# A change to a kernel

A Trainium2 kernel in raw Bass. Each change is traced through the code before it is run; then its result is given, and at the end why.

## The inputs

The reference program's inputs, by name, type and shape:

~~~text
r_dense_features: float32 [2048, 128]
ids: int32 [2048, 26]
tbl_0: float32 [1250, 128]
tbl_1: float32 [1250, 128]
tbl_2: float32 [1000, 128]
tbl_3: float32 [125000, 128]
tbl_4: float32 [12500, 128]
tbl_5: float32 [1000, 128]
tbl_6: float32 [1250, 128]
tbl_7: float32 [1250, 128]
tbl_8: float32 [12500, 128]
tbl_9: float32 [1250, 128]
tbl_10: float32 [1000, 128]
tbl_11: float32 [1250, 128]
tbl_12: float32 [1000, 128]
tbl_13: float32 [1000, 128]
tbl_14: float32 [1000, 128]
tbl_15: float32 [1000, 128]
tbl_16: float32 [1250, 128]
tbl_17: float32 [1250, 128]
tbl_18: float32 [12500, 128]
tbl_19: float32 [1000, 128]
tbl_20: float32 [1250, 128]
tbl_21: float32 [12500, 128]
tbl_22: float32 [1250, 128]
tbl_23: float32 [1000, 128]
tbl_24: float32 [12500, 128]
tbl_25: float32 [1000, 128]
W_top1: float32 [607, 512]
b_top1: float32 [512]
W_top2: float32 [512, 256]
b_top2: float32 [256]
W_top3: float32 [256, 1]
~~~

## The kernel

This version passes the check below. Lines that stand in the diff are not repeated here, as marked.

~~~python
from contextlib import ExitStack
import concourse.bass as bass
from concourse import mybir
F32 = mybir.dt.float32
F32R = mybir.dt.float32r
I32 = mybir.dt.int32
U32 = mybir.dt.uint32
ALU = mybir.AluOpType
ACT = mybir.ActivationFunctionType
P = 128
LOOKUP_TABLES = [2, 5, 10, 12, 13, 14]
def build(nc, aps, out):
    ids = aps["ids"]
    B, NTAB = ids.shape
    D = aps["r_dense_features"].shape[1]
    assert D == P
    F = NTAB + 1
    H1 = aps["W_top1"].shape[1]
    H2 = aps["W_top2"].shape[1]
# ... lines 20 to 27 stand in the diff
    NG = len(GATHER_TABLES)
    ROWS_PER_PART = aps[f"tbl_{LOOKUP_TABLES[0]}"].shape[0] // 125
    VP = 125
    KT = ROWS_PER_PART
    assert all(aps[f"tbl_{f}"].shape[0] == VP * KT for f in LOOKUP_TABLES)
    QUAD = 4
    QW = 32
    NA = F - 1
    GROUPS_STEP = 8
    STEPS = HALF // QUAD // GROUPS_STEP
    PER_BANK = 4
    K_PAIR = [(k, min(P, PAIRS - k)) for k in range(0, PAIRS, P)]
    T_BANKS = 8
    A_OF = [range(NA * b // T_BANKS, NA * (b + 1) // T_BANKS) for b in range(T_BANKS)]
# ... lines 42 to 104 stand in the diff
            n = 1
            while i + n < len(slots) and slots[i + n] - slots[i + n - 1] == slots[min(i + 1, len(slots) - 1)] - slots[i]:
                n += 1
            yield i, slots[i], (slots[i + 1] - slots[i] if n > 1 else 1), n
            i += n
    with ExitStack() as ctx:
        def sb(name, shape, dt=F32):
            return ctx.enter_context(nc.sbuf_tensor(name, shape, dt))
        def sem(name):
            return ctx.enter_context(nc.semaphore(name))
        ident = sb("ident", [P, P])
        ident_r = sb("ident_r", [P, P], F32R)
        ids_t = sb("ids_t", [NTAB, B - HALF], F32R)
        ids_tile = sb("ids_tile", [P, 4, NTAB], I32)
        vrow_i = sb("vrow_i", [VP, KT], I32)
        vrow = sb("vrow", [VP, KT])
        table_hi = sb("table_hi", [VP, NL, KT, D], F32R)
        table_lo = sb("table_lo", [VP, NL, KT, D], F32R)
        onehot = sb("onehot", [VP, 2, KT, HALF], F32R)
# ... lines 124 to 133 stand in the diff
        w3 = sb("w3", [P, H2 // P])
# ... lines 135 to 151 stand in the diff
        rows_landed = [sem(f"rows_landed{q}") for q in range(2)]
        dense_landed = [sem(f"dense_landed{q}") for q in range(2)]
# ... lines 154 to 160 stand in the diff
        hi_ready = sem("hi_ready")
        lo_ready = sem("lo_ready")
        w1_ready = sem("w1_ready")
        filled_ids = sem("filled_ids")
        filled_rows = sem("filled_rows")
        looked_up = sem("looked_up")
        filled_mlp = sem("filled_mlp")
        emptied = sem("emptied")
        idb_ready = sem("idb_ready")
        onehot_ready = sem("onehot_ready")
        gram_ready = sem("gram_ready")
        gram_act = sem("gram_act")
        gram_dve = sem("gram_dve")
        dense_kept = sem("dense_kept")
        y_stored = sem("y_stored")
# ... lines 176 to 203 stand in the diff
            sp.dma_start(w1_dense[:], W1[0:D, :]).then_inc(weights_landed, 16)
            sp.dma_start(w1_again[:], W1[D + PAIRS:2 * D + PAIRS, :]).then_inc(weights_landed, 16)
            for k, (k0, w) in enumerate(K_PAIR):
                sp.dma_start(w1_pair[0:w, k, :], W1[D + k0:D + k0 + w, :]).then_inc(weights_landed, 16)
            sp.dma_start(w2[:], W2.rearrange("(k p) n -> p k n", p=P)).then_inc(weights_landed, 16)
            with nc.allow_non_contiguous_dma(reason="biases and W3: a few hundred single values, once"):
# ... lines 210 to 321 stand in the diff
                    pe.wait_ge(weights_landed, 16 * N_WEIGHTS)
                    pe.wait_ge(emptied, after)
                ps = claim(start)
                cols = slice(n * P, (n + 1) * P)
                pe.matmul(ps[:, 0:ncol], w1_dense[:, cols], dense_mlp[:, 0:ncol], start=True, stop=False)
                for k, (k0, w) in enumerate(K_PAIR):
                    last = pe.matmul(ps[:, 0:ncol], w1_pair[0:w, k, cols], pairs_t[0:w, k, 0:ncol], start=False,
                                     stop=(k == len(K_PAIR) - 1))
                last.then_inc(filled_mlp, 1)
            def layer2(start, after, ncol, n):
                if n == 0:
                    pe.wait_ge(emptied, after)
                ps = claim(start)
                for k in range(H1 // P):
                    last = pe.matmul(ps[:, 0:ncol], w2[:, k, n * P:(n + 1) * P], h1[:, k, 0:ncol], start=(k == 0),
                                     stop=(k == H1 // P - 1))
                last.then_inc(filled_mlp, 1)
            def layer3(start, after, ncol):
                pe.wait_ge(emptied, after)
                ps = claim(start)
                for k in range(H2 // P):
# ... lines 343 to 371 stand in the diff
                            after = start + use[0]
                    elif stage == "layer2":
                        layer2(start, after, ncol, *arg)
                        if arg[0] == H2 // P - 1:
                            after = start + use[0]
                    elif stage == "layer3":
                        layer3(start, after, ncol)
            def transpose_ids(t, n):
                ps = claim(0)
                for i in range(n):
                    last = pe.transpose(ps[0:NTAB, i * P:(i + 1) * P], ids_f[:, t + i, :], ident[:])
# ... lines 383 to 411 stand in the diff
            mlp_use = [0]
            def bank(start):
                n = use[0]
                use[0] += 1
                return ring[:, bank_of(start, n), :]
# ... lines 417 to 439 stand in the diff
                act.wait_ge(emptied, start + use[0])
                act.copy(dense_mlp[:, 0:QUAD * ni].rearrange("d (j i) -> d j i", j=QUAD),
                         dense_t[:].rearrange("d (j i) -> d j i", j=QUAD)[:, :, i0:i0 + ni]).then_inc(dense_kept, 1)
            def mlp_bank(start, mlp0):
# ... lines 444 to 562 stand in the diff
        + ["W_top1", "b_top1", "W_top2", "b_top2", "W_top3"])
def kernel(**inputs):
    import numpy as np
    import concourse.bacc as bacc
    from concourse import mybir as mb
    from concourse.bass_utils import run_bass_kernel_spmd
    nc = bacc.Bacc("TRN2", target_bir_lowering=False, num_devices=1)
    arrays, aps = {}, {}
    for name in _INS:
        a = np.ascontiguousarray(inputs[name])
        arrays[f"in_{name}"] = a
        aps[name] = nc.dram_tensor(f"in_{name}", a.shape, mb.dt.from_np(a.dtype), kind="ExternalInput").ap()
    shape, dtype = _OUTS[0]
    out = nc.dram_tensor("out_y", shape, mb.dt.from_np(np.dtype(dtype)), kind="ExternalOutput").ap()
    build(nc, aps, out)
    r = run_bass_kernel_spmd(nc, [arrays], core_ids=[0])
    return r.results[0]["out_y"]
~~~

## The check

Each version is built for the chip and then run in the instruction-level simulator with its race detector on. The run must end, and the outputs must be finite and agree with the reference within bounds. A version can fail by a data race, a semaphore race, a deadlock, NaN or inf, wrong values, a read of memory that it has not written, or a refusal by the build. The simulator fills memory that was never written with NaN and refuses most reads of bytes that still belong to an earlier tile. The race detector takes semaphore waits and drains, with what follows from them, as order. Queue order serves between TensorE's matmuls and transposes, except in the row-tile case below; on another engine it does not order a compute instruction's write after an earlier compute instruction's read, whatever the distance. It also counts as data races, when nothing orders them, two engines on one PSUM bank and 32-partition quadrant, reads included; two matmuls from different row tiles of one tiling mode into one bank and quadrant; and two Pool instructions in which different Q7 cores both read or both write the same 16 partitions, the cores being counted from each operand's start partition. A wait on an engine's compute instruction covers its earlier compute instructions. Most reads of SBUF or PSUM bytes last written under another tensor's name are refused, padding included.

## Change 1, to the kernel above

~~~diff
--- before.py
+++ after.py
@@ -20,8 +20,8 @@
     PAIRS = F * (F - 1) // 2
     TILE = P
     HALF = 2 * TILE
-    CHUNK = 2 * HALF
-    NCHUNK = B // CHUNK
+    ROUND = 2 * HALF
+    NROUND = B // ROUND - 1
     NTILE = B // TILE
     NL = len(LOOKUP_TABLES)
     GATHER_TABLES = [f for f in range(NTAB) if f not in LOOKUP_TABLES]
@@ -42,63 +42,69 @@
     PAIR0 = [F * a - a * (a + 1) // 2 for a in range(F)]
     FEAT = [0] + [f + 1 for f in GATHER_TABLES]
     XGROUPS = [[0]] + [list(range(g, min(g + 4, len(FEAT)))) for g in range(1, len(FEAT), 4)]
+    RING = 3
     USES_X = len(XGROUPS)
     USES_MLP = T_BANKS + len(K_PAIR) + H1 // P + H2 // P + 1
-    USES_FIRST = 4 * USES_X + 2 * NL
-    USES_MIDDLE = USES_FIRST + USES_MLP
-    BASE = NTILE // 4 + NL + 1 + USES_X
-    assert USES_MIDDLE % 2 == 0 and NL <= STEPS and B % CHUNK == 0
+    USES_START = NTILE // 4 + NL + 1 + USES_X + 2 * USES_X + NL
+    USES_ROUND = 4 * USES_X + 2 * NL + USES_MLP
+    assert USES_ROUND % RING == 0 and NL <= STEPS and B % ROUND == 0 and NTILE % 4 == 0
+    NRAW = NL // 2
+    SPLIT_ORDER = [*range(NRAW, NL), *range(NRAW)]
     ROW_GROUPS_OF = [range(USES_X * i // (STEPS // 2), USES_X * (i + 1) // (STEPS // 2)) for i in range(STEPS // 2)]
-    FIRST, MIDDLE, LAST, END = range(4)
-    PIECES = {
-        FIRST: {},
-        MIDDLE: {(0, 1): ("layer1", 0), (0, 3): ("layer1", 1), (1, 1): ("layer1", 2), (1, 3): ("layer1", 3),
-                 (2, 1): ("layer2", 0), (2, 3): ("layer2", 1), (3, 1): ("layer3",)},
-        LAST: {(0, 0): ("layer1", 0), (0, 1): ("layer1", 1), (0, 2): ("layer1", 2), (0, 3): ("layer1", 3),
-               (1, 0): ("layer2", 0), (1, 1): ("layer2", 1), (1, 2): ("layer3",),
-               (2, 0): ("layer1", 0), (2, 1): ("layer1", 1), (2, 2): ("layer1", 2), (2, 3): ("layer1", 3),
-               (3, 0): ("layer2", 0), (3, 1): ("layer2", 1), (3, 2): ("layer3",)},
-    }
+    EARLY_ROWS_OF = [range(0) if m < NRAW else range(USES_X * (m - NRAW) // (NL - NRAW), USES_X * (m - NRAW + 1) // (NL - NRAW))
+                     for m in range(NL)]
+    START, FIRST, MIDDLE, LAST, END = range(5)
+    TILES = {START: (2, 3), FIRST: (0, 1, 2, 3), MIDDLE: (0, 1, 2, 3), LAST: (0, 1)}
+    BATCH = {FIRST: (0, P // 2), MIDDLE: (0, P), LAST: (0, P), END: (P // 2, P // 2)}
+    PIECES = {(0, 1): ("layer1", 0), (0, 3): ("layer1", 1), (1, 1): ("layer1", 2), (1, 3): ("layer1", 3),
+              (2, 1): ("layer2", 0), (2, 3): ("layer2", 1), (3, 1): ("layer3",)}
+    LAST_PIECES = {(0, 0): ("layer1", 0), (0, 1): ("layer1", 1), (0, 2): ("layer1", 2), (0, 3): ("layer1", 3),
+                   (1, 0): ("layer2", 0), (1, 1): ("layer2", 1), (1, 2): ("layer3",)}
     def stages(kind):
         if kind == END:
-            yield "dense", P // 2, P // 2
-            yield "pairs", (1, P // 2, P // 2)
+            yield "dense", *BATCH[END]
+            for b in range(T_BANKS):
+                yield "unblock", *BATCH[END], b
+            for k in range(len(K_PAIR)):
+                yield "pairs", *BATCH[END], k
             for n in range(H1 // P):
                 yield "layer1", n
             for n in range(H2 // P):
                 yield "layer2", n
             yield ("layer3",)
             return
-        for t in range(4):
+        looks = kind != LAST
+        for t in TILES[kind]:
             h, q = divmod(t, 2)
-            looks = kind != LAST or h == 0
-            if t == 0 and kind != FIRST:
-                yield "pairs", (1, 0, P)
-            if t == 2 and kind == LAST:
-                yield "dense", 0, P // 2
-                yield "pairs", (0, 0, P // 2)
-            if t == 3 and kind != LAST:
-                yield "dense", 0, P
             if looks and q == 0:
                 yield "spread", h, 0
+            if t == 0:
+                for b in range(T_BANKS):
+                    yield "unblock", *BATCH[kind], b
+            if t == 3:
+                yield "dense", *BATCH[kind + 1 if kind != MIDDLE else MIDDLE]
             for i in range(STEPS // 2):
                 s = q * (STEPS // 2) + i
                 yield "products", h, s
+                if t == 0 and i == 0:
+                    yield "pairs", *BATCH[kind], 0
                 if looks and s < NL:
-                    if s + 1 < NL:
-                        yield "spread", h, s + 1
                     yield "lookup", h, s
-                if t < 3 or kind != LAST:
+                if t == 0 and i == 0:
+                    yield "pairs", *BATCH[kind], 1
+                if looks or t == 0:
                     for g in ROW_GROUPS_OF[i]:
                         yield "rows", t + 1, g
-                if (t, i) in PIECES[kind]:
-                    yield PIECES[kind][t, i]
-    def ring_start(c):
-        return BASE if isinstance(c, int) and c == 0 else c * USES_MIDDLE + BASE + USES_FIRST - USES_MIDDLE
+                if t == 0 and i == 0:
+                    yield "pairs", *BATCH[kind], 2
+                if kind != START and (t, i) in (PIECES if looks else LAST_PIECES):
+                    yield (PIECES if looks else LAST_PIECES)[t, i]
+    def ring_start(r):
+        return r * USES_ROUND + USES_START
     def bank_of(start, n):
-        return ((BASE + USES_FIRST if not isinstance(start, int) else start) + n) % 2
-    def mlp_start(c):
-        return 0 if isinstance(c, int) and c == 0 else c * USES_MLP - USES_MLP
+        return ((USES_START if not isinstance(start, int) else start) + n) % RING
+    def mlp_start(r):
+        return r * USES_MLP
     def runs(slots):
         i = 0
         while i < len(slots):
@@ -124,10 +130,10 @@
         rows = sb("rows", [P, 2, 1 + NG, D])
         XT = [sb(f"xt{h}", [D, HALF, QW]) for h in range(2)]
         A = sb("A", [P, NA, P])
-        pairs_or_h1 = sb("pairs_or_h1", [P, max(QUAD * PAIRS, H1 // P * CHUNK)])
-        pairs_t_or_h2 = sb("pairs_t_or_h2", [P, max(len(K_PAIR), H2 // P) * CHUNK])
-        dense_t = sb("dense_t", [D, CHUNK])
-        dense_mlp = sb("dense_mlp", [D, CHUNK])
+        pairs_or_h1 = sb("pairs_or_h1", [P, max(QUAD * PAIRS, H1 // P * ROUND)])
+        pairs_t_or_h2 = sb("pairs_t_or_h2", [P, max(len(K_PAIR), H2 // P) * ROUND])
+        dense_t = sb("dense_t", [D, ROUND])
+        dense_mlp = sb("dense_mlp", [D, ROUND])
         w1_dense = sb("w1_dense", [D, H1])
         w1_pair = sb("w1_pair", [P, len(K_PAIR), H1])
         w2 = sb("w2", [P, H1 // P, H2])
@@ -135,17 +141,17 @@
         b1 = sb("b1", [P, H1 // P])
         b2 = sb("b2", [P, H2 // P])
         pairs = pairs_or_h1[:, 0:QUAD * PAIRS].rearrange("p (j x) -> p j x", j=QUAD)
-        h1 = pairs_or_h1[:, 0:H1 // P * CHUNK].rearrange("p (n s) -> p n s", s=CHUNK)
-        pairs_t = pairs_t_or_h2[:, 0:len(K_PAIR) * CHUNK].rearrange("p (k s) -> p k s", s=CHUNK)
-        h2 = pairs_t_or_h2[:, 0:H2 // P * CHUNK].rearrange("p (n s) -> p n s", s=CHUNK)
-        y_row = pairs_t_or_h2[0:1, H2 // P * CHUNK:(H2 // P + 1) * CHUNK]
+        h1 = pairs_or_h1[:, 0:H1 // P * ROUND].rearrange("p (n s) -> p n s", s=ROUND)
+        pairs_t = pairs_t_or_h2[:, 0:len(K_PAIR) * ROUND].rearrange("p (k s) -> p k s", s=ROUND)
+        h2 = pairs_t_or_h2[:, 0:H2 // P * ROUND].rearrange("p (n s) -> p n s", s=ROUND)
+        y_row = pairs_t_or_h2[0:1, H2 // P * ROUND:(H2 // P + 1) * ROUND]
         early = XT[1][:].rearrange("d s f -> d (s f)")
         raw = early[0:VP, 0:NL * KT * D].rearrange("p (u k d) -> p u k d", u=NL, k=KT)
         ids_all = dense_t[:, 0:NTILE * NTAB].bitcast(I32).rearrange("p (t f) -> p t f", f=NTAB)
         w1_again = early[:, NL * KT * D:NL * KT * D + H1]
         ids_f = early[:, NL * KT * D + H1:NL * KT * D + H1 + NTILE * NTAB].rearrange("p (t f) -> p t f", f=NTAB)
-        ring = ctx.enter_context(nc.psum_tensor("ring", [P, 2, 512], F32))
-        idb = ctx.enter_context(nc.psum_tensor("idb", [P, 2, 512], F32))
+        ring = ctx.enter_context(nc.psum_tensor("ring", [P, RING, 512], F32))
+        idb = ctx.enter_context(nc.psum_tensor("idb", [P, HALF], F32))
         gram = ctx.enter_context(nc.psum_tensor("gram", [P, 2, 2, 512], F32))
         ids_landed = sem("ids_landed")
         ids_slot = [sem(f"ids_slot{t}") for t in range(4)]
@@ -154,7 +160,8 @@
         weights_landed = sem("weights_landed")
         raw_landed = [sem(f"raw_landed{u}") for u in range(NL)]
         const_ready = sem("const_ready")
-        cleared = sem("cleared")
+        a_cleared = sem("a_cleared")
+        xt1_free = sem("xt1_free")
         ids_f_ready = sem("ids_f_ready")
         ident_r_ready = sem("ident_r_ready")
         vrow_ready = sem("vrow_ready")
@@ -176,28 +183,29 @@
         tiles_begun = sem("tiles_begun")
         block = ctx.enter_context(nc.Block())
         def product_views(h, s, j):
-            g0 = (h * STEPS + s) * GROUPS_STEP
+            g0 = ((1 - h) * STEPS + s) * GROUPS_STEP
             dst = A[QW * j:QW * j + F, :, g0:g0 + GROUPS_STEP].rearrange("b a (u g) -> b u g a", g=PER_BANK)
             src = gram[QW * j:QW * j + F, s % 2, :, 0:PER_BANK * QUAD * NA].rearrange(
                 "b u (g x) -> b u g x", g=PER_BANK)[:, :, :, NA * j:NA * (j + 1)]
             return dst, src
         @block.sync
         def _(sp):
-            def load_ids(c, t):
-                src = ids[bass.ds(c * CHUNK + t * TILE, TILE), :]
+            def load_ids(r, t):
+                src = ids[bass.ds(r * ROUND + (t + 2) * TILE, TILE), :]
                 sp.dma_start(ids_tile[:, t, :], src).then_inc(ids_slot[t], 16)
-            def load_dense(c, t):
-                src = aps["r_dense_features"][bass.ds(c * CHUNK + t * TILE, TILE), :]
+            def load_dense(r, t):
+                src = aps["r_dense_features"][bass.ds(r * ROUND + (t + 2) * TILE, TILE), :]
                 sp.dma_start(rows[:, t % 2, 0, :], src).then_inc(dense_landed[t % 2], 16)
-            def load_dense_after(c, t):
-                sp.wait_ge(filled_rows, USES_X * (4 * c + t - 1))
-                load_dense(c, t)
+            def load_dense_after(r, t):
+                sp.wait_ge(filled_rows, USES_X * (4 * r + t + 1))
+                load_dense(r, t)
+            load_ids(-1, 2)
+            sp.dma_start(ids_all[:], ids.rearrange("(t p) f -> p t f", p=P)).then_inc(ids_landed, 16)
+            load_ids(-1, 3)
             load_ids(0, 0)
-            sp.dma_start(ids_all[:], ids.rearrange("(t p) f -> p t f", p=P)).then_inc(ids_landed, 16)
-            for t in range(1, 4):
-                load_ids(0, t)
-            load_dense(0, 0)
-            load_dense(0, 1)
+            load_ids(0, 1)
+            load_dense(-1, 2)
+            load_dense(-1, 3)
             for j, f in enumerate(LOOKUP_TABLES):
                 sp.dma_start(raw[:, j], aps[f"tbl_{f}"].rearrange("(p k) d -> p k d", k=KT)).then_inc(raw_landed[j], 16)
             W1, W2 = aps["W_top1"], aps["W_top2"]
@@ -210,112 +218,111 @@
                 sp.dma_start(w3[:], aps["W_top3"].rearrange("(k p) o -> p (k o)", p=P)).then_inc(weights_landed, 16)
                 sp.dma_start(b1[:], aps["b_top1"].rearrange("(n p) -> p n", p=P)).then_inc(weights_landed, 16)
                 sp.dma_start(b2[:], aps["b_top2"].rearrange("(n p) -> p n", p=P)).then_inc(weights_landed, 16)
-            def next_ids(c, t):
-                sp.wait_ge(rows_landed[t % 2], 16 * NG * (2 * c + t // 2 + 1))
-                load_ids(c + 1, t)
-            load_dense_after(0, 2)
-            next_ids(0, 0)
-            load_dense_after(0, 3)
-            next_ids(0, 1)
-            with sp.Fori(1, NCHUNK - 1) as c:
-                load_dense_after(c, 0)
-                next_ids(c - 1, 2)
-                load_dense_after(c, 1)
-                next_ids(c - 1, 3)
-                load_dense_after(c, 2)
-                next_ids(c, 0)
-                load_dense_after(c, 3)
-                next_ids(c, 1)
-            load_dense_after(NCHUNK - 1, 0)
-            next_ids(NCHUNK - 2, 2)
-            load_dense_after(NCHUNK - 1, 1)
-            next_ids(NCHUNK - 2, 3)
-            load_dense_after(NCHUNK - 1, 2)
-            load_dense_after(NCHUNK - 1, 3)
+            def next_ids(r, t):
+                sp.wait_ge(rows_landed[t % 2], 16 * NG * (2 * r + t // 2 + 1))
+                load_ids(*((r, t + 2) if t < 2 else (r + 1, t - 2)))
+            with sp.Fori(0, NROUND) as r:
+                for t in range(4):
+                    load_dense_after(r, t)
+                    next_ids(r, t)
+            load_dense_after(NROUND, 0)
+            load_dense_after(NROUND, 1)
         @block.gpsimd
         def _(pool):
-            def gathers(c, t):
-                pool.wait_ge(ids_slot[t], 16 * (c + 1))
+            def gathers(r, t):
+                pool.wait_ge(ids_slot[t], 16 * (r + t // 2 + 1))
                 pool.sem_inc(tiles_begun, 1)
                 for r, f in enumerate(GATHER_TABLES):
                     pool.indirect_dma_start(
                         rows[:, t % 2, 1 + r, :], None, aps[f"tbl_{f}"],
                         bass.IndirectOffsetOnAxis(ap=ids_tile[:, t, f:f + 1].bitcast(U32), axis=0),
                     ).then_inc(rows_landed[t % 2], 16)
-            def gathers_after(c, t):
-                pool.wait_ge(filled_rows, USES_X * (4 * c + t - 1))
-                gathers(c, t)
+            def gathers_after(r, t):
+                pool.wait_ge(filled_rows, USES_X * (4 * r + t + 1))
+                gathers(r, t)
             pool.iota(vrow_i[:], pattern=[[1, KT]], base=0, channel_multiplier=KT).then_inc(const_ready, 1)
             pool.memset(ident[:], 0.0).then_inc(const_ready, 1)
             pool.wait_ge(const_ready, 2)
             pool.affine_select(out=ident[:], in_=ident[:], compare_op=ALU.not_equal, fill=1.0, base=0,
                                pattern=[[-1, P]], channel_multiplier=1).then_inc(const_ready, 1)
-            gathers(0, 0)
-            gathers(0, 1)
-            gathers_after(0, 2)
-            gathers_after(0, 3)
-            with pool.Fori(1, NCHUNK) as c:
+            gathers(-1, 2)
+            gathers(-1, 3)
+            with pool.Fori(0, NROUND) as r:
                 for t in range(4):
-                    gathers_after(c, t)
+                    gathers_after(r, t)
+            gathers_after(NROUND, 0)
+            gathers_after(NROUND, 1)
         @block.tensor
         def _(pe):
             use = [0]
             def claim(start):
                 n = use[0]
                 use[0] += 1
-                if not isinstance(start, int) or start + n >= 2:
-                    pe.wait_ge(emptied, start + n - 1)
+                if not isinstance(start, int) or start + n >= RING:
+                    pe.wait_ge(emptied, start + n - RING + 1)
                 return ring[:, bank_of(start, n), :]
-            def spread_ids(M, i, col):
-                f = LOOKUP_TABLES[i]
-                pe.matmul(idb[:, M % 2, 0:HALF], ident_r[0:NTAB, f:f + 1].to_broadcast([NTAB, P]),
+            def spread_ids(m, col):
+                f = LOOKUP_TABLES[m]
+                pe.matmul(idb[:, 0:HALF], ident_r[0:NTAB, f:f + 1].to_broadcast([NTAB, P]),
                           ids_t[:, col], start=True, stop=True).then_inc(idb_ready, 1)
-            def lookup(start, M, m, ready):
+            def lookup(start, buf, m, ready, col):
                 ps = claim(start)
                 pe.wait_ge(onehot_ready, ready)
                 for k in range(KT):
                     for part in (table_hi, table_lo):
-                        last = pe.matmul(ps[:, 0:HALF], part[:, m, k, :], onehot[:, M % 2, k, :],
+                        last = pe.matmul(ps[:, 0:HALF], part[:, m, k, :], onehot[:, buf, k, :],
                                          start=(k == 0 and part is table_hi), stop=(k == KT - 1 and part is table_lo))
+                    if k == 0 and m + 1 < NL:
+                        spread_ids(m + 1, col)
                 last.then_inc(looked_up, 1)
-            def transpose_rows(c, start, t, g):
+            def lookup_raw(m, col):
+                ps = claim(0)
+                pe.wait_ge(raw_landed[m], 16)
+                pe.wait_ge(onehot_ready, m + 1)
+                for k in range(KT):
+                    last = pe.matmul(ps[:, 0:HALF], raw[:, m, k, :], onehot[:, m % 2, k, :].bitcast(F32),
+                                     start=(k == 0), stop=(k == KT - 1))
+                    if k == 0 and m + 1 < NL:
+                        spread_ids(m + 1, col)
+                last.then_inc(looked_up, 1)
+            def transpose_rows(r, start, t, g):
                 q = t % 2
                 if g == 0:
-                    pe.wait_ge(dense_landed[q], 16 * (2 * c + t // 2 + 1))
-                    pe.wait_ge(rows_landed[q], 16 * NG * (2 * c + t // 2 + 1))
+                    pe.wait_ge(dense_landed[q], 16 * (2 * r + t // 2 + 2))
+                    pe.wait_ge(rows_landed[q], 16 * NG * (2 * r + t // 2 + 2))
                 ps = claim(start)
-                for i, r in enumerate(XGROUPS[g]):
-                    last = pe.transpose(ps[:, i * P:(i + 1) * P], rows[:, q, r, :], ident[:])
+                for i, row in enumerate(XGROUPS[g]):
+                    last = pe.transpose(ps[:, i * P:(i + 1) * P], rows[:, q, row, :], ident[:])
                 last.then_inc(filled_rows, 1)
-            def products(c, h, s):
-                n = 2 * STEPS * c + STEPS * h + s
+            def products(r, h, s):
+                n = STEPS * (2 * r + 1 + h) + s
                 if not isinstance(n, int) or n >= 2:
                     pe.wait_ge(gram_act, n - 1)
                     pe.wait_ge(gram_dve, n - 1)
                 for g in range(GROUPS_STEP):
                     s0 = (s * GROUPS_STEP + g) * QUAD
-                    four = XT[h][:, s0:s0 + QUAD, :].rearrange("d j f -> d (j f)")
-                    cols = XT[h][:, s0:s0 + QUAD, 0:NA]
+                    four = XT[1 - h][:, s0:s0 + QUAD, :].rearrange("d j f -> d (j f)")
+                    cols = XT[1 - h][:, s0:s0 + QUAD, 0:NA]
                     col = (g % PER_BANK) * QUAD * NA
                     last = pe.matmul(gram[:, s % 2, g // PER_BANK, col:col + QUAD * NA], four, cols,
                                      start=True, stop=True)
                 last.then_inc(gram_ready, 1)
-            def transpose_pairs(c, start, batch):
-                back, i0, ni = batch
-                steps = 2 * STEPS * (c - back) + 2 * STEPS * (i0 + ni) // P
-                pe.wait_ge(gram_act, steps)
-                pe.wait_ge(gram_dve, steps)
-                for span in A_OF:
-                    ps = claim(start)
-                    for i, a in enumerate(span):
-                        last = pe.transpose(ps[0:ni, i * P:(i + 1) * P], A[:, a, i0:i0 + ni], ident[:])
-                    last.then_inc(filled_mlp, 1)
-                pe.wait_ge(emptied, start + use[0])
-                for k0, w in K_PAIR:
-                    ps = claim(start)
-                    for j in range(QUAD):
-                        last = pe.transpose(ps[0:w, j * ni:(j + 1) * ni], pairs[0:ni, j, k0:k0 + w], ident[0:ni, 0:ni])
-                    last.then_inc(filled_mlp, 1)
+            def unblock(halves, start, i0, ni, b):
+                if b == 0:
+                    pe.wait_ge(gram_act, STEPS * halves)
+                    pe.wait_ge(gram_dve, STEPS * halves)
+                ps = claim(start)
+                for i, a in enumerate(A_OF[b]):
+                    last = pe.transpose(ps[0:ni, i * P:(i + 1) * P], A[:, a, i0:i0 + ni], ident[:])
+                last.then_inc(filled_mlp, 1)
+            def transpose_pairs(start, after, ni, k):
+                if k == 0:
+                    pe.wait_ge(emptied, after)
+                k0, w = K_PAIR[k]
+                ps = claim(start)
+                for j in range(QUAD):
+                    last = pe.transpose(ps[0:w, j * ni:(j + 1) * ni], pairs[0:ni, j, k0:k0 + w], ident[0:ni, 0:ni])
+                last.then_inc(filled_mlp, 1)
             def layer1(start, after, ncol, n):
                 if n == 0:
                     pe.wait_ge(w1_ready, 1)
@@ -343,29 +350,33 @@
                     last = pe.matmul(ps[0:1, 0:ncol], w3[:, k:k + 1], h2[:, k, 0:ncol], start=(k == 0),
                                      stop=(k == H2 // P - 1))
                 last.then_inc(filled_mlp, 1)
-            def chunk(c, kind, start):
+            def play(r, kind, start):
                 after = ncol = None
                 tile_done = 0
                 for stage, *arg in stages(kind):
                     if stage == "rows":
-                        transpose_rows(c, start, *arg)
+                        transpose_rows(r, start, *arg)
                         if arg[1] == USES_X - 1:
                             tile_done = use[0]
                     elif stage == "products":
                         if arg[1] % (STEPS // 2) == 0:
                             pe.wait_ge(emptied, start + tile_done)
-                        products(c, *arg)
+                        products(r, *arg)
                     elif stage == "spread":
                         h, m = arg
-                        col = c * CHUNK + HALF * (h + 1) if (kind, h) != (LAST, 0) else 0
-                        spread_ids((h + 1) * NL + m, m, bass.ds(col, HALF))
+                        spread_ids(m, bass.ds((2 * r + 1 + h) * HALF, HALF))
                     elif stage == "lookup":
                         h, m = arg
-                        M = (h + 1) * NL + m
-                        lookup(start, M, m, 2 * NL * c + M + 1)
+                        lookup(start, (h * NL + m) % 2, m, (2 * r + 2 + h) * NL + m + 1,
+                               bass.ds((2 * r + 1 + h) * HALF, HALF))
+                    elif stage == "unblock":
+                        unblock(2 * r + 2 if kind == END else 2 * r + 1, start, *arg)
+                        ncol, after = arg[1] * QUAD, start + use[0]
                     elif stage == "pairs":
-                        transpose_pairs(c, start, *arg)
-                        ncol, after = arg[0][2] * QUAD, start + use[0]
+                        i0, ni, k = arg
+                        transpose_pairs(start, after, ni, k)
+                        if k == len(K_PAIR) - 1:
+                            after = start + use[0]
                     elif stage == "layer1":
                         layer1(start, after, ncol, *arg)
                         if arg[0] == H1 // P - 1:
@@ -383,29 +394,36 @@
                 last.then_inc(filled_ids, 1)
             pe.wait_ge(const_ready, 3)
             pe.wait_ge(ids_f_ready, 1)
-            for t in range(0, NTILE, 4):
-                transpose_ids(t, min(4, NTILE - 2 - t))
-            pe.wait_ge(emptied, NTILE // 4)
+            transpose_ids(0, 2)
+            transpose_ids(2, 4)
+            pe.wait_ge(emptied, 1)
             pe.wait_ge(ident_r_ready, 1)
-            spread_ids(0, 0, slice(0, HALF))
+            col = slice(B - 2 * HALF, B - HALF)
+            spread_ids(0, col)
+            for t in range(6, NTILE - 2, 4):
+                transpose_ids(t, 4)
             for m in range(NL):
-                if m + 1 < NL:
-                    spread_ids(m + 1, m + 1, slice(0, HALF))
-                pe.wait_ge(hi_ready, m + 1)
-                pe.wait_ge(lo_ready, m + 1)
-                lookup(0, m, m, m + 1)
+                if m < NRAW:
+                    lookup_raw(m, col)
+                else:
+                    pe.wait_ge(hi_ready, m - NRAW + 1)
+                    pe.wait_ge(lo_ready, m - NRAW + 1)
+                    lookup(0, m % 2, m, m + 1, col)
+                for g in EARLY_ROWS_OF[m]:
+                    transpose_rows(-1, 0, 2, g)
             transpose_ids(NTILE - 2, 2)
-            for g in range(USES_X):
-                transpose_rows(0, 0, 0, g)
-            pe.wait_ge(cleared, 3)
+            pe.wait_ge(hi_ready, NL)
+            pe.wait_ge(lo_ready, NL)
+            pe.wait_ge(a_cleared, 2)
+            play(-1, START, 0)
             use[0] = 0
-            chunk(0, FIRST, ring_start(0))
-            with pe.Fori(1, NCHUNK - 1) as c:
+            play(0, FIRST, ring_start(0))
+            with pe.Fori(1, NROUND) as r:
                 use[0] = 0
-                chunk(c, MIDDLE, ring_start(c))
+                play(r, MIDDLE, ring_start(r))
             use[0] = 0
-            chunk(NCHUNK - 1, LAST, ring_start(NCHUNK - 1))
-            chunk(NCHUNK, END, ring_start(NCHUNK - 1))
+            play(NROUND, LAST, ring_start(NROUND))
+            play(NROUND, END, ring_start(NROUND))
         @block.scalar
         def _(act):
             use = [0]
@@ -417,23 +435,24 @@
             def store_lookup(start, h, m, ready):
                 act.wait_ge(looked_up, ready)
                 act.copy(XT[h][:, :, LOOKUP_TABLES[m] + 1], bank(start)[:, 0:HALF]).then_inc(emptied, 1)
-            def store_rows(c, start, t, g):
-                h, q = divmod(t % 4, 2)
+            def store_rows(r, start, t, g):
+                h, q = divmod((t + 2) % 4, 2)
                 xt = XT[h][:, q * TILE:(q + 1) * TILE, :]
-                act.wait_ge(filled_rows, USES_X * (4 * c + t) + g + 1)
+                act.wait_ge(filled_rows, USES_X * (4 * r + t + 2) + g + 1)
                 ps = bank(start)
-                for i, f0, step, n in runs([FEAT[r] for r in XGROUPS[g]]):
+                for i, f0, step, n in runs([FEAT[row] for row in XGROUPS[g]]):
                     last = act.copy(xt[:, :, f0:f0 + step * (n - 1) + 1:step].rearrange("d s f -> d f s"),
                                     ps[:, i * P:(i + n) * P].rearrange("d (f s) -> d f s", f=n))
                 if g == 0:
                     if t == 4:
-                        act.wait_ge(dense_kept, c + 1)
+                        act.wait_ge(dense_kept, r + 2)
                     w = TILE // QUAD
-                    last = act.copy(dense_t[:].rearrange("d (j i) -> d j i", j=QUAD)[:, :, t % 4 * w:(t % 4 + 1) * w],
+                    i0 = (2 * h + q) * w
+                    last = act.copy(dense_t[:].rearrange("d (j i) -> d j i", j=QUAD)[:, :, i0:i0 + w],
                                     ps[:, 0:P].rearrange("d (i j) -> d j i", j=QUAD))
                 last.then_inc(emptied, 1)
-            def store_products(c, h, s):
-                act.wait_ge(gram_ready, 2 * STEPS * c + STEPS * h + s + 1)
+            def store_products(r, h, s):
+                act.wait_ge(gram_ready, STEPS * (2 * r + 1 + h) + s + 1)
                 act.copy(*product_views(h, s, 2))
                 act.copy(*product_views(h, s, 3)).then_inc(gram_act, 1)
             def keep_dense(start, i0, ni):
@@ -444,119 +463,133 @@
                 act.wait_ge(filled_mlp, mlp0 + mlp_use[0] + 1)
                 mlp_use[0] += 1
                 return bank(start)
-            def store_pairs(start, mlp0, batch, stores):
-                back, i0, ni = batch
-                for span in A_OF:
-                    ps = mlp_bank(start, mlp0)
-                    for i, a in enumerate(span):
-                        n = NA - a
-                        blk = ps[0:ni, i * P:(i + 1) * P].rearrange("p (j b) -> p j b", j=QUAD)
-                        last = act.copy(pairs[0:ni, :, PAIR0[a]:PAIR0[a] + n], blk[:, :, a + 1:F])
-                    last.then_inc(emptied, 1)
-                act.wait_ge(y_stored, 16 * stores)
-                for k, (k0, w) in enumerate(K_PAIR):
-                    ps = mlp_bank(start, mlp0)
-                    act.copy(pairs_t[0:w, k, 0:QUAD * ni], ps[0:w, 0:QUAD * ni]).then_inc(emptied, 1)
+            def store_unblocked(start, mlp0, i0, ni, b):
+                ps = mlp_bank(start, mlp0)
+                for i, a in enumerate(A_OF[b]):
+                    n = NA - a
+                    blk = ps[0:ni, i * P:(i + 1) * P].rearrange("p (j b) -> p j b", j=QUAD)
+                    last = act.copy(pairs[0:ni, :, PAIR0[a]:PAIR0[a] + n], blk[:, :, a + 1:F])
+                last.then_inc(emptied, 1)
+            def store_pairs(start, mlp0, stores, i0, ni, k):
+                if k == 0 and stores is not None:
+                    act.wait_ge(y_stored, 16 * stores)
+                k0, w = K_PAIR[k]
+                ps = mlp_bank(start, mlp0)
+                act.copy(pairs_t[0:w, k, 0:QUAD * ni], ps[0:w, 0:QUAD * ni]).then_inc(emptied, 1)
             def store_layer(start, mlp0, h_next, bias, ncol, n):
                 act.wait_ge(weights_landed, 16 * N_WEIGHTS)
                 ps = mlp_bank(start, mlp0)
                 act.activation(h_next[:, n, 0:ncol], ps[:, 0:ncol], ACT.Relu, bias=bias[:, n:n + 1]).then_inc(emptied, 1)
-            def store_y(c, start, mlp0, batch):
-                back, i0, ni = batch
+            def store_y(r, start, mlp0, kind):
+                i0, ni = BATCH[kind]
                 ps = mlp_bank(start, mlp0)
                 act.copy(y_row[0:1, 0:QUAD * ni].rearrange("o (i j) -> o j i", j=QUAD),
                          ps[0:1, 0:QUAD * ni].rearrange("o (j i) -> o j i", j=QUAD)).then_inc(emptied, 1)
                 act.wait_ge(emptied, start + use[0])
-                dst = out[bass.ds((c - back) * CHUNK + QUAD * i0, QUAD * ni), :]
-                act.dma_start(dst.rearrange("s o -> o s"), y_row[0:1, 0:QUAD * ni]).then_inc(y_stored, 16)
-            def chunk(c, kind, start, mlp0, stores):
-                batch = None
+                for i in range(i0, i0 + ni, P // 2):
+                    first = r * ROUND + (HALF if kind == END else 0 if i == 0 else -HALF)
+                    y = y_row[0:1, QUAD * (i - i0):QUAD * (i - i0) + HALF]
+                    act.dma_start(out[bass.ds(first, HALF), :].rearrange("s o -> o s"), y).then_inc(y_stored, 16)
+            def play(r, kind, start, mlp0, stores):
+                ncol = kind != START and QUAD * BATCH[kind][1]
                 for stage, *arg in stages(kind):
                     if stage == "rows":
-                        store_rows(c, start, *arg)
+                        store_rows(r, start, *arg)
                     elif stage == "products":
-                        store_products(c, *arg)
+                        store_products(r, *arg)
                     elif stage == "lookup":
                         h, m = arg
-                        store_lookup(start, 1 - h, m, 2 * NL * c + (h + 1) * NL + m + 1)
+                        store_lookup(start, h, m, (2 * r + 2 + h) * NL + m + 1)
                     elif stage == "dense":
                         keep_dense(start, *arg)
+                    elif stage == "unblock":
+                        store_unblocked(start, mlp0, *arg)
                     elif stage == "pairs":
-                        batch = arg[0]
-                        store_pairs(start, mlp0, batch, stores)
-                        stores = stores + 1
+                        store_pairs(start, mlp0, stores, *arg)
                     elif stage == "layer1":
-                        store_layer(start, mlp0, h1, b1, QUAD * batch[2], *arg)
+                        store_layer(start, mlp0, h1, b1, ncol, *arg)
                     elif stage == "layer2":
-                        store_layer(start, mlp0, h2, b2, QUAD * batch[2], *arg)
+                        store_layer(start, mlp0, h2, b2, ncol, *arg)
                     elif stage == "layer3":
-                        store_y(c, start, mlp0, batch)
-            act.sem_inc(y_stored, 16)
-            for t in range(0, NTILE, 4):
-                act.wait_ge(filled_ids, t // 4 + 1)
-                n = min(4, NTILE - 2 - t) * P
-                act.copy(ids_t[:, t * P:t * P + n], bank(0)[0:NTAB, 0:n]).then_inc(emptied, 1)
+                        store_y(r, start, mlp0, kind)
+            def store_ids(col, n, ready):
+                act.wait_ge(filled_ids, ready)
+                act.copy(ids_t[:, col:col + n], bank(0)[0:NTAB, 0:n]).then_inc(emptied, 1)
+            store_ids(B - 2 * HALF, HALF, 1)
+            for t in range(2, NTILE - 2, 4):
+                store_ids((t - 2) * P, 4 * P, (t + 2) // 4 + 1)
+            n_split = 0
             for m in range(NL):
-                act.wait_ge(raw_landed[m], 16)
-                act.copy(table_hi[:, m], raw[:, m]).then_inc(hi_ready, 1)
-                if m >= 1:
-                    store_lookup(0, 0, m - 1, m)
-            store_lookup(0, 0, NL - 1, NL)
-            act.wait_ge(filled_ids, NTILE // 4 + 1)
-            act.copy(ids_t[:, 0:HALF], bank(0)[0:NTAB, 0:HALF]).then_inc(emptied, 1)
-            act.wait_ge(cleared, 3)
-            for g in range(USES_X):
-                store_rows(0, 0, 0, g)
-            use[0] = 0
-            chunk(0, FIRST, ring_start(0), mlp_start(0), 1)
-            with act.Fori(1, NCHUNK - 1) as c:
+                for j in SPLIT_ORDER[n_split:(m + 1) * (NL // 2 + 1)]:
+                    act.wait_ge(raw_landed[j], 16)
+                    act.copy(table_hi[:, j], raw[:, j]).then_inc(hi_ready, 1)
+                    n_split += 1
+                store_lookup(0, 0, m, m + 1)
+                for g in EARLY_ROWS_OF[m]:
+                    store_rows(-1, 0, 2, g)
+            store_ids(B - 2 * HALF, HALF, NTILE // 4 + 1)
+            act.wait_ge(xt1_free, 1)
+            play(-1, START, 0, 0, None)
+            use[0] = mlp_use[0] = 0
+            play(0, FIRST, ring_start(0), mlp_start(0), None)
+            with act.Fori(1, NROUND) as r:
                 use[0] = mlp_use[0] = 0
-                chunk(c, MIDDLE, ring_start(c), mlp_start(c), c)
+                play(r, MIDDLE, ring_start(r), mlp_start(r), 2 * r - 1)
             use[0] = mlp_use[0] = 0
-            chunk(NCHUNK - 1, LAST, ring_start(NCHUNK - 1), mlp_start(NCHUNK - 1), NCHUNK - 1)
-            chunk(NCHUNK, END, ring_start(NCHUNK - 1), mlp_start(NCHUNK - 1), NCHUNK + 1)
-            act.wait_ge(y_stored, 16 * (NCHUNK + 2))
+            play(NROUND, LAST, ring_start(NROUND), mlp_start(NROUND), 2 * NROUND - 1)
+            play(NROUND, END, ring_start(NROUND), mlp_start(NROUND), 2 * NROUND + 1)
+            act.wait_ge(y_stored, 16 * (2 * NROUND + 2))
         @block.vector
         def _(dve):
-            def one_hot(M, ready, free):
+            def one_hot(buf, ready, free):
                 dve.wait_ge(idb_ready, ready)
                 if free is not None:
                     dve.wait_ge(looked_up, free)
-                dve.tensor_tensor(onehot[:, M % 2], idb[0:VP, M % 2, 0:HALF].unsqueeze(1).to_broadcast([VP, KT, HALF]),
+                dve.tensor_tensor(onehot[:, buf], idb[0:VP, 0:HALF].unsqueeze(1).to_broadcast([VP, KT, HALF]),
                                   vrow[:].unsqueeze(2).to_broadcast([VP, KT, HALF]), ALU.is_equal).then_inc(onehot_ready, 1)
+            def lower_part(n):
+                m = SPLIT_ORDER[n]
+                dve.wait_ge(hi_ready, n + 1)
+                dve.tensor_tensor(table_lo[:, m], raw[:, m], table_hi[:, m].bitcast(F32), ALU.subtract).then_inc(lo_ready, 1)
+            dve.memset(A[:], 0.0).then_inc(a_cleared, 1)
             dve.wait_ge(ids_landed, 16)
             dve.tensor_copy(ids_f[:], ids_all[:]).then_inc(ids_f_ready, 1)
             dve.wait_ge(const_ready, 3)
             dve.tensor_copy(ident_r[:], ident[:]).then_inc(ident_r_ready, 1)
             dve.tensor_copy(vrow[:], vrow_i[:]).then_inc(vrow_ready, 1)
+            dve.memset(XT[0][:, :, F:QW], 0.0).then_inc(a_cleared, 1)
             dve.wait_ge(vrow_ready, 1)
             for m in range(NL):
-                dve.wait_ge(hi_ready, m + 1)
-                dve.tensor_tensor(table_lo[:, m], raw[:, m], table_hi[:, m].bitcast(F32), ALU.subtract).then_inc(lo_ready, 1)
-                one_hot(m, m + 1, m - 1 if m >= 2 else None)
+                if m >= NRAW:
+                    lower_part(m - NRAW)
+                one_hot(m % 2, m + 1, m - 1 if m >= 2 else None)
+            for n in range(NL - NRAW, NL):
+                lower_part(n)
             dve.wait_ge(weights_landed, 16 * N_WEIGHTS)
             dve.tensor_tensor(w1_dense[:], w1_dense[:], w1_again[:], ALU.add).then_inc(w1_ready, 1)
             dve.wait_ge(lo_ready, NL)
+            dve.wait_ge(looked_up, NRAW)
             dve.wait_ge(w1_ready, 1)
             dve.wait_ge(filled_ids, NTILE // 4 + 1)
-            for h in range(2):
-                dve.memset(XT[h][:, :, F:QW], 0.0).then_inc(cleared, 1)
-            dve.memset(A[:], 0.0).then_inc(cleared, 1)
-            def chunk(c, kind):
+            dve.memset(XT[1][:, :, F:QW], 0.0).then_inc(xt1_free, 1)
+            def play(r, kind):
                 for stage, *arg in stages(kind):
                     if stage == "products":
                         h, s = arg
-                        dve.wait_ge(gram_ready, 2 * STEPS * c + STEPS * h + s + 1)
+                        dve.wait_ge(gram_ready, STEPS * (2 * r + 1 + h) + s + 1)
                         dve.tensor_copy(*product_views(h, s, 0))
                         dve.tensor_copy(*product_views(h, s, 1)).then_inc(gram_dve, 1)
-                    elif stage == "spread":
+                    elif stage == "spread" or stage == "lookup" and arg[1] + 1 < NL:
                         h, m = arg
-                        M = (h + 1) * NL + m
-                        one_hot(M, 2 * NL * c + M + 1, 2 * NL * c + M - 1)
-            chunk(0, FIRST)
-            with dve.Fori(1, NCHUNK - 1) as c:
-                chunk(c, MIDDLE)
-            chunk(NCHUNK - 1, LAST)
+                        if stage == "lookup":
+                            m += 1
+                        n = (2 * r + 2 + h) * NL + m
+                        one_hot((h * NL + m) % 2, n + 1, n - 1)
+            play(-1, START)
+            play(0, FIRST)
+            with dve.Fori(1, NROUND) as r:
+                play(r, MIDDLE)
+            play(NROUND, LAST)
 N_WEIGHTS = 9
 _OUTS = [((2048, 1), 'float32')]
 _INS = (["r_dense_features", "ids"] + [f"tbl_{i}" for i in range(26)]
~~~

### Trace

1. Hunks in order.
   - Constants: CHUNK becomes ROUND, NROUND is B // ROUND - 1, and RING = 3. USES_START and USES_ROUND are new, and there is a new START kind of stage list.
   - PSUM: `ring` goes from 2 to 3 banks, and `idb` shrinks to [P, 256].
   - Semaphores: `cleared` becomes `a_cleared` and `xt1_free`.
   - SP and Pool: loads of ids, dense and rows are renumbered by r from -1, with tile t + 2.
   - PE: `spread_ids` moves inside `lookup`. `lookup_raw`, `unblock` and early row transposes are new. `play(-1, START, 0)` is new.
   - ACT: mirrors these, with the split order and two y DMAs per round.
   - DVE: A and the XT[0] padding are cleared early, the XT[1] padding late. `one_hot` follows the lookups.

2. Constants. NTAB = 26, F = 27, NA = 26, NL = 6 and NG = 20. FEAT has 21 entries, so XGROUPS has 6 groups and USES_X = 6. NTILE = 16, NROUND = 3, STEPS = 8. The pieces give H1 = 512 and H2 = 256, so USES_MLP = 8+3+4+2+1 = 18. USES_START = 4+6+1+6+12+6 = 35, and USES_ROUND = 24+12+18 = 54, divisible by 3.

3. Does the PE claim that many? The prologue has 4 id transposes (t = 0, 2, 6, 10), 6 lookups, 6 early row groups and 1 last id transpose, which is 17. START adds rows 3 and 4 (12) and 6 lookups, for 35. FIRST adds 24+12+18 = 54. ACT takes banks in the same order: ids, then each lookup followed by its early rows, then the last ids. The counts agree.

4. `ids_t`, width 1792. The first two tiles go to columns 1536:1792, and tiles 2..13 to 0:1536. Tiles 14 and 15 then overwrite 1536:1792. Could that overwrite precede the first half's spreads? ACT waits `filled_ids` 5, which PE increments after those spreads, and a wait on an engine's compute instruction covers its earlier compute instructions. Round 2 with h = 1 reads (4+1+1)·256 = 1536, the right half. Closed.

5. Single `idb`. Can spread m+1 overwrite ids that DVE still reads? `lookup` has `pe.wait_ge(onehot_ready, ready)` before `spread_ids(m + 1, col)`, and ready counts one_hot m. The first spread of a half follows lookup 5, which waited for the last one_hot. One-hot buffers alternate with m. `dve.wait_ge(looked_up, free)` with n - 1 covers lookup n - 2, the previous reader. Closed. PSUM comes to 6 + 1 + 8 = 15 KiB. How raw PSUM tensors are aligned to banks is not printed, so nothing is built on it.

6. XT[1], which aliases raw, w1_again and ids_f. Before its memset, DVE waits `lo_ready` NL, `looked_up` NRAW, `w1_ready` and `filled_ids` 5. These cover the splits (and ACT's reads through `hi_ready`), the three raw lookups, the weight sum and the id transposes. ACT takes `xt1_free` before START writes XT[1]. Closed. `a_cleared` has two increments, both from DVE, and PE waits 2, so A and the XT[0] padding are covered.

7. XT[0], read by START's products. `play(-1, START, 0)` has h = 1, and `products` reads `XT[1 - h]` = XT[0]. Its writers are ACT's six `store_lookup(0, 0, m, m + 1)` and the early `store_rows(-1, 0, 2, g)`, where (t+2)%4 = 0 gives half 0, q 0. Which wait puts these writes before the first products?

8. Number the prologue's bank uses. Ids take 0..3. Lookups 0, 1, 2 take 4, 5, 6. Lookup 3 takes 7, then rows g = 0, 1 take 8, 9. Lookup 4 takes 10, rows g = 2, 3 take 11, 12. Lookup 5 takes 13, rows g = 4, 5 take 14, 15. The last ids take 16. EARLY_ROWS_OF[5] = range(4, 6) confirms the tail.

9. PE's waits on `emptied`: `claim` waits start + n - RING + 1, so use 16 waits 14. That covers uses 0..13, lookup 5 included, but not uses 14 and 15. Row groups 4 and 5 of the first tile need `emptied` 16.

10. Does `play` add that wait? It sets `tile_done = 0`, and START passes start = 0. The first stages of START at t = 2 are spread (1, 0) and then products (1, 0). At s = 0 the line `pe.wait_ge(emptied, start + tile_done)` waits for 0, which is no wait. In `products`, n = 8·(-2+1+1)+0 = 0, so the gram waits are skipped as well. The prologue's `use[0]` of 17 does not enter that wait.

11. Do other PE waits carry the order?
    - `hi_ready` NL: ACT reaches 6 at m = 1 (the slices are [0:4], then [4:8]), long before rows 4 and 5.
    - `lo_ready` NL: DVE's lower parts wait on `hi_ready`. The DVE instructions before them include one-hots that wait `looked_up`, which is a PE increment. None follows ACT's row stores 14 and 15.
    - `a_cleared` 2 is early DVE work.
    - `spread_ids` waits on nothing.

    So nothing orders them.

12. Do the bytes overlap? Products s = 0 take `XT[0][:, s0:s0 + QUAD, :]`, all 32 feature slots of samples 0..31. `store_rows` for g = 4, 5 writes the slots of the last gathered features, for samples 0..127. They overlap. This is a PE read of SBUF against an ACT write, with no path from `emptied` 15 or 16. The next claim, lookup 0 of START (use 17), waits 15 and comes after products s = 0. The two row stores may well still be running then, since PE only transposes two id tiles between. If the read wins, it meets memory not yet written.

13. Later kinds: FIRST has start = 35 and tile_done 0, so it waits 35, which covers START. MIDDLE and LAST start from ring_start(r) and do the same. START's second tile has a nonzero tile_done of 17 plus its lookups and rows, which covers rows 3. Only START's first group is uncovered.

14. Remaining places. Slot waits: dense and gather reloads wait `filled_rows` 6(4r+t+1), which is 6 for r = 0, t = 0, after tile t = 2 of round -1. Semaphore targets for `dense_landed` and `rows_landed` at r = -1, t = 2 are 16(-2+1+2) = 16 and NG times that. y: LAST and MIDDLE write two 256-halves, END one and FIRST one, so 1+2+2+2+1 = 8 = 2·3+2 stores. All agree.

15. Weighing. The deciding fault is the first products of START. They read XT[0] slots of row groups 4 and 5 with `emptied` known only to reach 14, where 16 is needed. The missing order holds on every schedule, so the race detector should report PE against ACT on XT[0]. A read of unwritten bytes would be the same fault seen through timing. The forecast is a data race.

Verdict before the run: it fails with a data race (chance of passing: 6 in 100).

### Result

The version failed with a data race.

~~~text
RaceCondition: Single-core race (core 0)
READ(xt0) without proper synchronization with prior op WRITE(xt0) which is Activation instruction #24, but this READ is only synchronized with Activation instructions through #23.
Prior Instruction I-2871 : ACT TensorCopy wait:S[filled_rows]>=5 out=[dt.float32@xt0_set+19:[[8192, 128], [1, 4], [32, 128]]] in=[dt.float32@ring_set+1024:[[1536, 128], [1, 512]]]  update:S[emptied]++1
Current Instruction I-879 :  PE Matmult wait:S[emptied]>=0 out=[dt.float32@gram_set:[[2048, 128], [1, 104]]] in=[dt.float32@xt0_set:[[8192, 128], [32, 4], [1, 26]], dt.float32@xt0_set:[[8192, 128], [1, 128]]] start_tensor_calc=True stop_tensor_calc=True tile_size=(128, 128) tile_position=(0, 0) 
~~~

## Trying a fix

Steps 9 to 12 found this fault: I-879 is the first START product on xt0, whose wait is `emptied` >= 0, and I-2871, with `filled_rows` >= 5, stores row group 4. `tile_done` must begin at the claims already made, 17, which covers groups 4 and 5.

~~~diff
--- before.py
+++ after.py
@@ -353,5 +353,5 @@
             def play(r, kind, start):
                 after = ncol = None
-                tile_done = 0
+                tile_done = use[0]
                 for stage, *arg in stages(kind):
                     if stage == "rows":
~~~

START now waits for `emptied` 17 before its first product, so both last row stores and the last id copy are covered. ACT reaches 17 before it waits for `xt1_free`, and needs only `filled_ids` 5 and row groups that PE has already signalled, so no cycle arises. FIRST, MIDDLE and LAST enter with `use[0]` = 0 and keep their waits; END has no products. The counts stay as traced. What remains is a fault that this first race hid. Chance of passing: 87 in 100.

The patched version passed the check.

The run confirms that this one line was enough in the simulator; the patched version was not run on a chip. It cures the fault. Two phrases of the try overstate: "must begin" at 17 (16 covers the row stores; the extra order is on the last id copy), and "needs only `filled_ids` 5 and row groups" (ACT also waits `raw_landed` and `looked_up`). By the printed code, a `pe.wait_ge(emptied, 16)` before `play(-1, START, 0)` would order the two row stores as well; that was not run.

## Why change 1 failed

In the passing kernel, `chunk(0, FIRST, ring_start(0))` started at BASE = 17, so its wait for `start + tile_done` covered the whole prologue.

The rule comes from the check: PE reads what ACT wrote, and queue order does not reach across engines, so semaphore waits or drains, with what follows from them, must order the read after that write. The Trainium skill's architecture page calls unsynchronized access to the same memory by two engines a real hazard, so a chip could read stale slots (not run).

The trace in hindsight. The forecast was right, by the real cause. Steps 9 and 10 decided it. One false phrase, step 12: "PE only transposes two id tiles between"; PE also issues the `spread_ids` matmul for (1, 0) before the first product. The other counts recomputed agree: 17 prologue uses, 35 and 54 claims, 8 y stores. The message names row group 4; group 5 has the same gap and the same cure, though no run shows it named. The patched version, which passed with only `tile_done` changed, leaves the other places of steps 4 to 6 and 14 with no reported fault in the simulator.

To carry over. When a prologue is folded into a shared routine whose wait is computed as start plus a local count, recompute that wait for the first call and check that it, or another wait before the read, covers the last prologue store whose bytes that call reads.
